# A change to a kernel

A Trainium2 kernel in Tile for eight cores. Each change is traced through the code before it is run; then its result is given, and at the end why.

## The inputs

From the reference program:

~~~python
kernel_name = 'mk_adj_preln_d4_adj_r2_604ab9'
~~~

The reference program's inputs, by name, type and shape, before any split over the cores:

~~~text
x: bfloat16 [4096, 128]
adj: bfloat16 [4096, 4096]
L0_gnn_W: bfloat16 [128, 128]
L0_gnn_b: bfloat16 [128]
L0_gnn_gamma: bfloat16 [128]
L0_gnn_beta: bfloat16 [128]
L1_gnn_W: bfloat16 [128, 128]
L1_gnn_b: bfloat16 [128]
L2_gnn_W: bfloat16 [128, 128]
L2_gnn_B: bfloat16 [128]
L2_gnn_mu: bfloat16 [1]
L2_gnn_sigma: bfloat16 [1]
L3_gnn_weight: bfloat16 [128, 128]
L3_gnn_bias: bfloat16 [128]
~~~

## The kernel

This version passes the check below.

~~~python
import math
from contextlib import ExitStack
import concourse.bass as bass
from concourse import mybir
BF = mybir.dt.bfloat16
F32 = mybir.dt.float32
ACT = mybir.ActivationFunctionType
ALU = mybir.AluOpType
AX = mybir.AxisListType
def input_shard_spec():
    a = ("core_a", "core_b", "hbm")
    return {"x": (a, None), "adj": (a, None)}
def kernel(tc, ins, outs):
    nc = tc.nc
    adj, out = ins["adj"], outs[0]
    G = [list(range(8))]
    with ExitStack() as es:
        pool = es.enter_context(tc.sbuf_pool(name="sb", bufs=1))
        st = es.enter_context(tc.sbuf_pool(name="st", bufs=3))
        ps = es.enter_context(tc.psum_pool(name="ps", bufs=2))
        def T(shape, dt, name, tag=None):
            return pool.tile(shape, dt, name=name, tag=tag or name)
        xn = T([128, 4, 128], BF, "xn")
        nc.sync.dma_start(out=xn[:], in_=ins["x"][:, :].rearrange("(p t) f -> p t f", t=4))
        W = [T([128, 128], BF, n) for n in ["L0_gnn_W", "L1_gnn_W", "L2_gnn_W", "L3_gnn_weight"]]
        nc.scalar.dma_start(out=W[0][:], in_=ins["L0_gnn_W"][:, :])
        b0 = T([128, 128], BF, "b0")
        nc.scalar.dma_start(out=b0[:], in_=bass.AP(ins["L0_gnn_b"], 0, [[0, 128], [1, 128]]))
        nc.scalar.preload_act_table_set("natural_log_exp_and_others")
        raw = [[T([128, 1024], BF, f"raw{t}{c}") for c in range(4)] for t in range(4)]
        adjv = adj[:, :].rearrange("(p t) c -> t p c", t=4)
        for t in range(4):
            for c in range(4):
                nc.sync.dma_start(out=raw[t][c][:], in_=adjv[t][:, c * 1024:(c + 1) * 1024])
        B2 = T([128, 128], BF, "B2")
        musg = T([128, 2], BF, "musg")
        cols = T([128, 3], BF, "cols")
        b3 = T([1, 128], BF, "b3")
        nc.sync.dma_start(out=musg[:, 0:1], in_=bass.AP(ins["L2_gnn_mu"], 0, [[0, 128], [1, 1]]))
        nc.sync.dma_start(out=musg[:, 1:2], in_=bass.AP(ins["L2_gnn_sigma"], 0, [[0, 128], [1, 1]]))
        for k, n in enumerate(["L0_gnn_gamma", "L0_gnn_beta", "L1_gnn_b"]):
            nc.sync.dma_start(out=cols[:, k:k + 1], in_=bass.AP(ins[n], 0, [[1, 128], [1, 1]]))
        for k, n in enumerate(["L1_gnn_W", "L2_gnn_W", "L3_gnn_weight"]):
            nc.sync.dma_start(out=W[k + 1][:], in_=ins[n][:, :])
        nc.sync.dma_start(out=B2[:], in_=bass.AP(ins["L2_gnn_B"], 0, [[0, 128], [1, 128]]))
        nc.sync.dma_start(out=b3[:], in_=bass.AP(ins["L3_gnn_bias"], 0, [[128, 1], [1, 128]]))
        pid = nc.vector.partition_id()
        wz = T([128, 512], BF, "wz")
        nc.vector.memset(wz[:], 0.0)
        ident = T([128, 128], BF, "ident")
        nc.gpsimd.memset(ident[:], 1.0)
        nc.gpsimd.affine_select(out=ident[:], in_=ident[:], pattern=[[-1, 128]], compare_op=ALU.is_equal,
                                fill=0.0, base=0, channel_multiplier=1)
        odiv = T([128, 1], BF, "odiv")
        nc.gpsimd.memset(odiv[:], 1.0 / 128)
        mhalf = T([128, 4], F32, "mhalf")
        nc.gpsimd.memset(mhalf[:], -0.5)
        tiny = T([128, 1], F32, "tiny")
        nc.gpsimd.memset(tiny[:], 1e-12)
        ones = T([128, 128], BF, "ones")
        nc.gpsimd.memset(ones[:], 1.0)
        onesf = T([128, 128], F32, "onesf")
        nc.gpsimd.memset(onesf[:], 1.0)
        cen = T([128, 128], BF, "cen")
        nc.vector.tensor_scalar(cen[:], ident[:], -1.0 / 128, None, ALU.add)
        nid = T([128, 128], BF, "nid")
        nc.vector.tensor_scalar(nid[:], ident[:], -1.0, 1.0, ALU.mult, ALU.add)
        at = [T([128, 32, 128], BF, f"at{b}") for b in range(4)]
        S = [T([128, 32, 128], BF, f"S{b}") for b in range(4)]
        bnst = T([128, 4, 6], F32, "bnst")
        bnall = T([128, 8, 24], F32, "bnall")
        ev0 = [e[:, h] for e in [T([128, 2, 8, 128], BF, f"ev0{h}", tag=f"evo{h}") for h in range(2)] for h in range(2)]
        def bcst(cc, s, dst, src):
            inc = cc.remote_dma_broadcast_einops(dst, src, remote_sem=s, repeat="R p f -> S p R f")
            cc.wait_inc(s, inc, acquire=[dst])
        def blk(b):
            return slice(b * 128, (b + 1) * 128)
        class Plan:
            now, act, aq, late = 0.0, 0.0, [], []
        P = Plan()
        P.aq, P.late = [], []
        def later(t, fn):
            P.late.append((t, len(P.late), fn))
        def flush(t):
            while True:
                due = [e for e in P.late if e[0] <= t]
                if due:
                    e = min(due)
                    P.late[P.late.index(e)] = (1e9, e[1], None)
                    e[2]()
                    continue
                if P.aq and max(P.act, P.aq[0][0]()) <= t:
                    ready, cost, fn = P.aq.pop(0)
                    P.act = max(P.act, ready()) + cost
                    fn(P.act)
                    continue
                break
        def until(ok):
            t = P.now
            while not ok():
                t += 0.1
                flush(t)
        def step(dt):
            P.now += dt
            flush(P.now)
        xT = T([128, 512], BF, "xT")
        res = [xT]
        def ln_blk(b, Wl, emit, tag="m", onact=False):
            lnp = ps.tile([128, 512], F32, name="lnp", tag=tag)
            xs = st.tile([128, 128], BF, name="xs")
            sq = st.tile([128, 128], BF, name="sq")
            hh = st.tile([128, 128], BF, name="hh")
            rst = st.tile([128, 1], F32, name="rst")
            rr = list(res)
            def p0():
                for k, r in enumerate(rr):
                    nc.tensor.matmul(lnp[:, 0:128], lhsT=cen[:], rhs=r[:, blk(b)], start=k == 0, stop=k == len(rr) - 1)
            def p1():
                if onact:
                    nc.scalar.activation(sq[:], lnp[:, 0:128], ACT.Square)
                    nc.scalar.activation(hh[:], lnp[:, 0:128], ACT.Relu)
                    return
                nc.vector.tensor_copy(xs[:], lnp[:, 0:128])
                nc.vector.tensor_tensor(sq[:], xs[:], xs[:], ALU.mult)
                nc.vector.tensor_scalar(hh[:], xs[:], 0.0, None, ALU.max)
            def p2():
                nc.tensor.matmul(lnp[:, 256:257], lhsT=sq[:], rhs=odiv[:], start=True, stop=True)
                nc.tensor.matmul(lnp[:, 128:256], lhsT=hh[:], rhs=Wl[:], start=True, stop=True)
            def p3():
                nc.vector.tensor_scalar(rst[:], lnp[:, 256:257], 1e-5, None, ALU.add)
                nc.gpsimd.tensor_tensor(rst[:], rst[:], mhalf[:, 0:1], ALU.pow)
            def p4():
                emit(lnp[:, 128:256], rst)
            return p0, p1, p2, p3, p4
        es.enter_context(tc.manual_schedule(engines={mybir.EngineType.PE, mybir.EngineType.DVE,
                                                     mybir.EngineType.Activation, mybir.EngineType.Pool}))
        colf = T([128, 3], F32, "colf")
        hb1 = T([128, 1], F32, "hb1")
        msf = T([128, 2], F32, "msf")
        gc = T([128, 4], F32, "gc")
        gd = T([128, 3], F32, "gd")
        def consts():
            nc.vector.tensor_copy(colf[:], cols[:])
            nc.vector.tensor_scalar(hb1[:], colf[:, 2:3], 0.5, None, ALU.mult)
            nc.vector.tensor_copy(msf[:], musg[:])
            nc.vector.reciprocal(gc[:, 0:1], msf[:, 0:1])
            nc.vector.tensor_scalar(gc[:, 1:2], gc[:, 0:1], 2.0, None, ALU.mult)
            nc.vector.tensor_tensor(gc[:, 2:3], msf[:, 1:2], msf[:, 1:2], ALU.mult)
            nc.vector.reciprocal(gc[:, 2:3], gc[:, 2:3])
            nc.vector.tensor_scalar(gc[:, 2:3], gc[:, 2:3], -0.5, None, ALU.mult)
            nc.vector.tensor_tensor(gc[:, 3:4], gc[:, 0:1], gc[:, 0:1], ALU.mult)
            nc.vector.tensor_tensor(gc[:, 3:4], gc[:, 3:4], gc[:, 2:3], ALU.mult)
            nc.vector.reciprocal(gd[:, 0:1], msf[:, 1:2])
            nc.vector.tensor_scalar(gd[:, 0:1], gd[:, 0:1], 0.5 ** 0.5, None, ALU.mult)
            nc.vector.tensor_scalar(gd[:, 2:3], gc[:, 3:4], math.log(2 / math.pi ** 0.5), None, ALU.add)
            nc.vector.scalar_tensor_tensor(gd[:, 1:2], gd[:, 0:1], -1.0, gc[:, 0:1], ALU.mult, ALU.mult)
        u = [T([128, 4096], F32, f"u{b}") for b in range(4)]
        flat = [[m[b][:].rearrange("p a b -> p (a b)") for b in range(4)] for m in (at, S)]
        def mask(b, h=2):
            sl = slice(0, 4096) if h == 2 else slice(h * 2048, h * 2048 + 2048)
            nc.vector.tensor_scalar(flat[1][b][:, sl], flat[0][b][:, sl], 0.5, None, ALU.is_lt)
            if h == 0:
                return
            d = flat[1][b][:, bass.ds(pid * 512 + b * 128, 128)]
            nc.vector.tensor_tensor(d, d, nid[:], ALU.mult)
        def lnop(b, h):
            sl = slice(h * 2048, (h + 1) * 2048)
            nc.scalar.activation(u[b][:, sl], flat[0][b][:, sl], ACT.Ln, bias=tiny[:])
        CH = 1024
        nmul = [0] * 16
        def chunk(m, k, n=1):
            b, c = divmod(k, 4)
            return m[b][:, c * CH:(c + n) * CH]
        def ebuf(k, n=1):
            b, c = divmod(k, 4)
            v = u[b][:].bitcast(BF).rearrange("p (c h x) -> p c h x", c=4, h=2)
            return v[:, c:c + n, 0, :]
        def uop(k, n=2):
            x = chunk(u, k, n)
            nc.scalar.activation(x, x, ACT.Exp, scale=-1.0)
        def qop(k):
            x = chunk(u, k)
            nc.vector.scalar_tensor_tensor(x, x, gc[:, 1:2], x, ALU.subtract, ALU.mult)
        def eop(k, n=2, gauss=False):
            x = chunk(u, k, n).rearrange("p (c x) -> p c x", c=n)
            if gauss:
                nc.scalar.activation(ebuf(k, n), x, ACT.Derivative_Erf, scale=gd[:, 0:1], bias=gd[:, 1:2])
            else:
                nc.scalar.activation(ebuf(k, n), x, ACT.Exp, scale=gc[:, 2:3], bias=gd[:, 2:3])
        def mul(k):
            s_ = chunk(flat[1], k)
            nc.vector.tensor_tensor(s_, s_, ebuf(k)[:, 0, :], ALU.mult)
            nmul[k] = 2
        def pmul(k, h):
            s_ = chunk(flat[1], k)[:, h * 512:(h + 1) * 512]
            nc.gpsimd.tensor_tensor(s_, s_, ebuf(k)[:, 0, h * 512:(h + 1) * 512], ALU.mult)
            nmul[k] += 1
        dn = T([128, 4], F32, "dn")
        d3 = T([128, 4], F32, "d3")
        d3m = T([128, 4], F32, "d3m")
        s0n = T([128, 4, 128], F32, "s0n")
        mine0 = [T([128, 128], BF, f"mine0{b}") for b in range(4)]
        dbc = T([128, 512], F32, "dbc")
        y0 = T([128, 512], F32, "y0")
        with tc.collective(replica_groups=G, shared_outs=ev0 + [bnall[:]], sems=5) as cc:
            def warm(n):
                wp = ps.tile([128, 512], F32, name="wp", tag="acc3", bufs=1)
                for _ in range(n):
                    nc.tensor.matmul(wp[:], lhsT=wz[:, 0:128], rhs=wz[:], start=True, stop=True)
            warm(6)
            xps = ps.tile([128, 512], BF, name="xps", tag="m")
            for t in range(4):
                nc.tensor.transpose(xps[:, blk(t)], xn[:, t, :], ident[:])
            nc.vector.tensor_copy(xT[:], xps[:])
            warm(2)
            lx = ps.tile([128, 512], F32, name="lnp", tag="m")
            nc.tensor.matmul(lx[:], lhsT=cen[:], rhs=xT[:], start=True, stop=True)
            sq0 = T([128, 512], BF, "sq0", tag="r1")
            hh0 = T([128, 512], BF, "hh0", tag="r2")
            rst0 = T([128, 4], F32, "rst0")
            nc.scalar.activation(sq0[:], lx[:], ACT.Square)
            nc.scalar.activation(hh0[:], lx[:], ACT.Relu)
            def tchunk(b, c):
                n = b * 4 + c
                tp = ps.tile([128, 8, 128], BF, name="tp", tag="m" if n >= 5 and n % 3 == 2 else "tp")
                for k in range(8):
                    rr, q = k // 4, k % 4
                    nc.tensor.transpose(tp[:, k, :], raw[b][c][:, rr * 512 + q:(rr + 1) * 512:4], ident[:])
                nc.vector.tensor_copy(at[b][:, c * 8:(c + 1) * 8, :], tp[:])
            def rchunk(b, c):
                for k in range(c * 8, c * 8 + 8):
                    nc.tensor.matmul(rsps[:, b:b + 1], lhsT=at[b][:, k, :], rhs=ones[:, 0:1], start=k == 0, stop=k == 31)
            def rsum(b):
                nc.vector.tensor_scalar(dn[:, b:b + 1], rsps[:, b:b + 1], 1e-6, None, ALU.add)
                nc.gpsimd.tensor_tensor(dn[:, b:b + 1], dn[:, b:b + 1], mhalf[:, 0:1], ALU.pow)
            def rsend(b):
                nc.vector.tensor_scalar(mine0[b][:], s0n[:, b, :], dn[:, b:b + 1], None, ALU.mult)
                bcst(cc, cc.sems[b], ev0[b], mine0[b][:])
            def rdiag(b):
                nc.gpsimd.tensor_scalar(dg[:, blk(b)], ident[:], dn[:, b:b + 1], None, ALU.mult)
            def rdbc(b):
                nc.tensor.matmul(dps[:, blk(b)], lhsT=onesf[:], rhs=dg[:, blk(b)], start=True, stop=True)
            def rd3():
                nc.vector.tensor_scalar(d3[:], rsps[:, 0:4], 1.0, 1e-30, ALU.add, ALU.max)
                nc.vector.tensor_scalar(d3m[:], rsps[:, 0:4], 1.0, 0.0, ALU.add, ALU.is_gt)
            acc = {}
            def unit0(q, b):
                if q == 0:
                    acc[b] = ps.tile([128, 128], F32, name=f"acc{b}", bufs=1)
                for r in range(8):
                    nc.tensor.matmul(acc[b][:], lhsT=ev0[q][:, r, :], rhs=at[b][:, r * 4 + q, :],
                                     start=q == 0 and r == 0, stop=q == 3 and r == 7)
            def lnh(b, h):
                P.act = max(P.act, 7.5 + 3.3 * b + 1.6 * h) + 1.9
                lnop(b, h)
            tchunk(0, 0)
            warm(1)
            pv0 = ps.tile([128, 512], F32, name="lnp", tag="m")
            for b in range(4):
                nc.tensor.matmul(pv0[:, b:b + 1], lhsT=sq0[:, blk(b)], rhs=odiv[:], start=True, stop=True)
            nc.vector.tensor_scalar(rst0[:], pv0[:, 0:4], 1e-5, None, ALU.add)
            nc.gpsimd.tensor_tensor(rst0[:], rst0[:], mhalf[:], ALU.pow)
            pw0 = ps.tile([128, 512], F32, name="lnp", tag="m")
            for b in range(4):
                nc.tensor.matmul(pw0[:, blk(b)], lhsT=hh0[:, blk(b)], rhs=W[0][:], start=True, stop=True)
            rsps = ps.tile([128, 512], F32, name="lnp", tag="m")
            dps = ps.tile([128, 512], F32, name="dps", tag="acc3", bufs=1)
            dg = T([128, 512], F32, "dg", tag="rn")
            units = {10: [(0, 0)], 11: [(0, 1)], 13: [(0, 2)], 14: [(1, 0)], 15: [(1, 1)]}
            for k in range(1, 18):
                b, c = divmod(k, 4)
                if k < 16:
                    tchunk(b, c)
                    if c % 2 == 1:
                        lnh(b, c // 2)
                if k == 3:
                    for j in range(4):
                        nc.vector.scalar_tensor_tensor(s0n[:, j, :], pw0[:, blk(j)], rst0[:, j:j + 1], b0[:], ALU.mult, ALU.add)
                b2, c2 = divmod(k - 2, 4)
                if k >= 2:
                    rchunk(b2, c2)
                    if c2 == 3:
                        rsum(b2)
                    if c2 == 0 and b2 > 0:
                        rsend(b2 - 1)
                    if c2 == 1 and b2 > 0:
                        rdiag(b2 - 1)
                    if c2 == 3 and b2 > 0:
                        rdbc(b2 - 1)
                    if k == 17:
                        nc.vector.tensor_copy(dbc[:, 0:384], dps[:, 0:384])
                for e in units.get(k, []):
                    unit0(*e)
                if k in (9, 13):
                    mask((k - 9) // 4)
            unit0(1, 2)
            rsend(3)
            rdiag(3)
            nc.scalar.preload_act_table_set("exp_and_others")
            for e in [(0, 3), (1, 3), (2, 0)]:
                unit0(*e)
            dps = ps.tile([128, 512], F32, name="lnp", tag="m")
            rdbc(3)
            nc.vector.tensor_copy(dbc[:, 384:512], dps[:, 384:512])
            rd3()
            consts()
            mask(2)
            for e in [(2, 1), (2, 2), (2, 3)]:
                unit0(*e)
            for b in range(4):
                unit0(3, b)
            for b in range(4):
                nc.vector.tensor_tensor(y0[:, blk(b)], acc[b][:], dbc[:, blk(b)], ALU.mult)
                if b > 0:
                    nc.vector.bn_stats(bnst[:, b - 1, :], y0[:, blk(b - 1)])
            nc.vector.bn_stats(bnst[:, 3, :], y0[:, blk(3)])
            bcst(cc, cc.sems[4], bnall[:], bnst[:].rearrange("p a b -> p (a b)"))
            nc.gpsimd.tensor_tensor(d3[:], d3[:], mhalf[:], ALU.pow)
            for k in range(0, 8, 2):
                uop(k)
            warm(12)
        ACTS = [(-1.0, "u", 8, 2), (-0.9, "u", 10, 2), (1.1, "u", 12, 2), (3.5, "u", 14, 1), (5.4, "e", 0, 2), (6.5, "u", 15, 1),
                (8.6, "e", 2, 2), (8.7, "e", 4, 2), (8.8, "e", 6, 1), (13.9, "e", 7, 1), (14.9, "e", 8, 1),
                (17.0, "g", 9, 1), (17.1, "g", 10, 2), (17.2, "g", 12, 2), (17.3, "g", 14, 2)]
        for t, o, k, n in ACTS:
            later(t, {"u": lambda k=k, n=n: uop(k, n), "e": lambda k=k, n=n: eop(k, n),
                      "g": lambda k=k, n=n: eop(k, n, True)}[o])
        for k, t in enumerate([-0.1, 0.0, 1.2, 2.4, 3.6, 6.2, 8.2, 9.8, 11.0]):
            later(t, lambda k=k: qop(k))
        for k in range(4):
            for h in range(2):
                later([7.7, 9.9, 11.2, 13.4][k] + 1.1 * h, lambda k=k, h=h: pmul(k, h))
        for k, t in zip(range(4, 16), [17.9, 18.5, 19.1, 19.6, 20.4, 20.9, 22.0, 22.6, 24.0, 24.6, 26.0, 26.6]):
            later(t, lambda k=k: mul(k))
        later(21.3, lambda: mask(3))
        later(1.0, lambda: nc.vector.tensor_tensor(d3[:], d3[:], d3m[:], ALU.mult))
        ev = [[T([128, 8, 128], BF, f"ev{l}{q}", tag=f"raw{l}{q}") for q in range(4)] for l in range(4)]
        ev4 = [T([128, 8, 2, 128], BF, f"ev4{h}", tag=f"evo{h}") for h in range(2)]
        mine = [[T([128, 128], BF, f"mine{l}{b}") for b in range(4)] for l in range(5)]
        with tc.collective(replica_groups=G, shared_outs=[e[:] for l in ev for e in l] + [e[:] for e in ev4], sems=20) as cc:
            sent = set()
            def send(l, b):
                sent.add((l, b))
                bcst(cc, cc.sems[l * 4 + b], ev[l][b][:], mine[l][b][:])
            ORDER = [(0, 0), (0, 1), (1, 0), (1, 1), (2, 0), (2, 1), (0, 2), (1, 2),
                     (3, 0), (3, 1), (2, 2), (3, 2), (0, 3), (1, 3), (2, 3), (3, 3)]
            UNIT = 0.53
            def agg(l, M, done):
                acc = [ps.tile([128, 128], F32, name=f"acc{b}", bufs=1) for b in range(4)]
                for q, b in ORDER:
                    until(lambda: (l, q) in sent )
                    for r in range(8):
                        nc.tensor.matmul(acc[b][:], lhsT=ev[l][q][:, r, :], rhs=M[b][:, r * 4 + q, :],
                                         start=q == 0 and r == 0, stop=q == 3 and r == 7)
                    step(UNIT)
                    if q == 3:
                        done(b, acc[b])
            mv = T([128, 2], F32, "mv")
            nc.vector.bn_aggr(mv[:], bnall[:].rearrange("p a b -> p (a b)"))
            ab = T([128, 2], F32, "ab")
            nc.vector.tensor_scalar(ab[:, 0:1], mv[:, 1:2], 1e-5, None, ALU.add)
            nc.gpsimd.tensor_tensor(ab[:, 0:1], ab[:, 0:1], mhalf[:, 0:1], ALU.pow)
            nc.vector.tensor_tensor(ab[:, 0:1], ab[:, 0:1], colf[:, 0:1], ALU.mult)
            nm = T([128, 1], F32, "nm")
            nc.vector.tensor_scalar(nm[:], mv[:, 0:1], -1.0, None, ALU.mult)
            nc.vector.scalar_tensor_tensor(ab[:, 1:2], nm[:], ab[:, 0:1], colf[:, 1:2], ALU.mult, ALU.add)
            r0 = T([128, 512], BF, "r0")
            res.append(r0)
            def scaled(l, b):
                def emit(pw, rst):
                    nc.vector.tensor_scalar(mine[l][b][:], pw, rst[:], None, ALU.mult)
                    send(l, b)
                return emit
            def relu_bn(b):
                if b % 2 == 0:
                    nc.scalar.activation(r0[:, blk(b)], y0[:, blk(b)], ACT.Relu, bias=ab[:, 1:2], scale=ab[:, 0:1])
                    return
                t0 = st.tile([128, 128], F32, name="t0")
                nc.vector.tensor_scalar(t0[:], y0[:, blk(b)], ab[:, 0:1], ab[:, 1:2], ALU.mult, ALU.add)
                nc.vector.tensor_scalar(r0[:, blk(b)], t0[:], 0.0, None, ALU.max)
            parts = {}
            parts = [ln_blk(b, W[1], scaled(0, b), "m" if b < 2 else "tp", True) for b in range(4)]
            relu_bn(0)
            relu_bn(1)
            parts[0][0]()
            parts[1][0]()
            parts[0][1]()
            relu_bn(2)
            relu_bn(3)
            warm(1)
            parts[0][2]()
            parts[0][3]()
            parts[1][1]()
            parts[2][0]()
            parts[1][2]()
            parts[1][3]()
            parts[3][0]()
            warm(1)
            parts[2][1]()
            parts[0][4]()
            parts[2][2]()
            parts[2][3]()
            warm(1)
            parts[3][1]()
            parts[1][4]()
            parts[3][2]()
            parts[3][3]()
            parts[2][4]()
            parts[3][4]()
            warm(3)
            P.now = 0.0
            flush(P.now)
            def at_time(t):
                P.now = max(P.now, t)
                flush(P.now)
            def silu(dst, a):
                th = st.tile([128, 128], F32, name="th")
                nc.scalar.activation(th[:], a[:], ACT.Tanh, bias=hb1[:], scale=0.5)
                zb = st.tile([128, 128], F32, name="zb")
                nc.vector.tensor_scalar(zb[:], a[:], colf[:, 2:3], 0.5, ALU.add, ALU.mult)
                nc.vector.scalar_tensor_tensor(dst, th[:], 1.0, zb[:], ALU.add, ALU.mult)
            x1 = T([128, 512], BF, "x1")
            def l1a(b, a):
                silu(x1[:, blk(b)], a)
                def rest():
                    pw = ps.tile([128, 128], F32, name="pw", tag="tp")
                    nc.tensor.matmul(pw[:], lhsT=x1[:, blk(b)], rhs=W[1][:], start=True, stop=True)
                    nc.vector.tensor_copy(mine[1][b][:], pw[:])
                    send(1, b)
                later(P.now + 1.0, rest)
            agg(0, at, l1a)
            r1 = T([128, 512], BF, "r1")
            res.append(r1)
            def chain(b, Wl, emit, t, tag='m'):
                p = ln_blk(b, Wl, emit, tag)
                later(t, p[0])
                later(t + 0.2, p[1])
                later(t + 0.7, p[2])
                later(t + 0.8, p[3])
                later(t + 1.6, p[4])
            def l1b(b, a):
                silu(r1[:, blk(b)], a)
                def emit(pw, rst):
                    nc.vector.scalar_tensor_tensor(mine[2][b][:], pw, rst[:], B2[:], ALU.mult, ALU.add)
                    send(2, b)
                chain(b, W[2], emit, P.now + 1.0)
            agg(1, at, l1b)
            r2 = T([128, 512], BF, "r2")
            res.append(r2)
            def l2(b, a):
                nc.vector.tensor_scalar(r2[:, blk(b)], a[:], math.pi ** 0.5 / 2, None, ALU.mult)
                def emit(pw, rst):
                    nc.vector.tensor_scalar(mine[3][b][:], pw, rst[:], d3[:, b:b + 1], ALU.mult, ALU.mult)
                    send(3, b)
                chain(b, W[3], emit, P.now + 0.5)
            acc = [ps.tile([128, 128], F32, name=f"acc{b}", bufs=1) for b in range(4)]
            rn = T([128, 4, 128], F32, "rn")
            rdone = set()
            def resid(b):
                rdone.add(b)
                pr = ps.tile([128, 512], F32, name="lnp", tag="m")
                for k, r in enumerate(res):
                    nc.tensor.matmul(pr[:, 0:128], lhsT=r[:, blk(b)], rhs=ident[:], start=k == 0, stop=False)
                nc.tensor.matmul(pr[:, 0:128], lhsT=ones[0:1, :], rhs=b3[:], start=False, stop=True)
                nc.vector.tensor_copy(rn[:, b, :], pr[:, 0:128])
            outv = out[:, :].rearrange("(r p h b) f -> h p r (b f)", r=8, h=2, b=2, p=128)
            po = {}
            def l2unit(js, b, first, last):
                until(lambda: all((2, q) in sent for q in {j % 4 for j in js}) and all(nmul[4 * b + c] == 2 for c in {j // 8 for j in js}))
                for n, j in enumerate(js):
                    nc.tensor.matmul(acc[b][:], lhsT=ev[2][j % 4][:, j // 4, :], rhs=S[b][:, j, :],
                                     start=first and n == 0, stop=last and n == 7)
                step(UNIT)
                if last:
                    l2(b, acc[b])
                    later(P.now + 2.5, lambda: resid(b))
            def l3unit(q, b):
                until(lambda: (3, q) in sent)
                if q == 0:
                    po[b] = ps.tile([128, 128], F32, name=f"po{b}", tag=f"acc{b}" if b < 2 else "tp", bufs=1 if b < 2 else 2)
                if q == 3:
                    nc.tensor.matmul(po[b][:], lhsT=ident[:], rhs=mine[3][b][:], start=False, stop=False)
                for r in range(8):
                    nc.tensor.matmul(po[b][:], lhsT=at[b][:, r * 4 + q, :], rhs=ev[3][q][:, r, :],
                                     start=q == 0 and r == 0, stop=q == 3 and r == 7)
                step(UNIT)
                if q == 3:
                    until(lambda: b in rdone)
                    nc.vector.scalar_tensor_tensor(mine[4][b][:], po[b][:], d3[:, b:b + 1], rn[:, b, :], ALU.mult, ALU.add)
                    bcst(cc, cc.sems[16 + b], ev4[b // 2][:, :, b % 2, :], mine[4][b][:])
                    if b % 2:
                        nc.sync.dma_start(out=outv[b // 2], in_=ev4[b // 2][:].rearrange("p r b f -> p r (b f)"))
            def qj(q):
                return [r * 4 + q for r in range(8)]
            for q in range(4):
                if q == 3:
                    at_time(21.2)
                l2unit(qj(q), 0, q == 0, q == 3)
            for q in range(4):
                l2unit(qj(q), 1, q == 0, q == 3)
            at_time(23.9)
            for q in range(4):
                l2unit(qj(q), 2, q == 0, q == 3)
            for h in range(4):
                if h == 2:
                    at_time(27.5)
                l2unit(range(h * 8, h * 8 + 8), 3, h == 0, h == 3)
            at_time(31.0)
            for q in range(4):
                for b in range(4):
                    l3unit(q, b)
            flush(1e7)
~~~

## The check

Each version is built for the chip and then run in the instruction-level simulator with its race detector on. The run must end, and the outputs must be finite and agree with the reference within bounds. A version can fail by a data race, a semaphore race, a deadlock, NaN or inf, wrong values, a read of memory that it has not written, or a refusal by the build. The simulator fills memory that was never written with NaN and refuses most reads of bytes that still belong to an earlier tile. Tile gives a tile its slot at its first write; tiles of one tag take their slots in the order in which the code first writes them, while other ready work may be reordered; a deadlock over slots is found when the kernel is built.

## Change 1, to the kernel above

~~~diff
--- before.py
+++ after.py
@@ -159,7 +159,7 @@
         def mask(b, h=2):
             sl = slice(0, 4096) if h == 2 else slice(h * 2048, h * 2048 + 2048)
             nc.vector.tensor_scalar(flat[1][b][:, sl], flat[0][b][:, sl], 0.5, None, ALU.is_lt)
-            if h == 0:
+            if h == 1:
                 return
             d = flat[1][b][:, bass.ds(pid * 512 + b * 128, 128)]
             nc.vector.tensor_tensor(d, d, nid[:], ALU.mult)
@@ -175,23 +175,31 @@
             b, c = divmod(k, 4)
             v = u[b][:].bitcast(BF).rearrange("p (c h x) -> p c h x", c=4, h=2)
             return v[:, c:c + n, 0, :]
+        seen = set()
         def uop(k, n=2):
+            seen.update(("u", k + i) for i in range(n))
             x = chunk(u, k, n)
             nc.scalar.activation(x, x, ACT.Exp, scale=-1.0)
         def qop(k):
+            assert ("u", k) in seen
+            seen.add(("q", k))
             x = chunk(u, k)
             nc.vector.scalar_tensor_tensor(x, x, gc[:, 1:2], x, ALU.subtract, ALU.mult)
         def eop(k, n=2, gauss=False):
+            assert all(("u" if gauss else "q", k + i) in seen for i in range(n)), k
+            seen.update(("e", k + i) for i in range(n))
             x = chunk(u, k, n).rearrange("p (c x) -> p c x", c=n)
             if gauss:
                 nc.scalar.activation(ebuf(k, n), x, ACT.Derivative_Erf, scale=gd[:, 0:1], bias=gd[:, 1:2])
             else:
                 nc.scalar.activation(ebuf(k, n), x, ACT.Exp, scale=gc[:, 2:3], bias=gd[:, 2:3])
         def mul(k):
+            assert ("e", k) in seen, k
             s_ = chunk(flat[1], k)
             nc.vector.tensor_tensor(s_, s_, ebuf(k)[:, 0, :], ALU.mult)
             nmul[k] = 2
         def pmul(k, h):
+            assert ("e", k) in seen, k
             s_ = chunk(flat[1], k)[:, h * 512:(h + 1) * 512]
             nc.gpsimd.tensor_tensor(s_, s_, ebuf(k)[:, 0, h * 512:(h + 1) * 512], ALU.mult)
             nmul[k] += 1
@@ -296,6 +304,7 @@
             unit0(1, 2)
             rsend(3)
             rdiag(3)
+            mask(2)
             nc.scalar.preload_act_table_set("exp_and_others")
             for e in [(0, 3), (1, 3), (2, 0)]:
                 unit0(*e)
@@ -304,7 +313,7 @@
             nc.vector.tensor_copy(dbc[:, 384:512], dps[:, 384:512])
             rd3()
             consts()
-            mask(2)
+            mask(3, 1)
             for e in [(2, 1), (2, 2), (2, 3)]:
                 unit0(*e)
             for b in range(4):
@@ -318,21 +327,21 @@
             nc.gpsimd.tensor_tensor(d3[:], d3[:], mhalf[:], ALU.pow)
             for k in range(0, 8, 2):
                 uop(k)
+            mask(3, 0)
             warm(12)
-        ACTS = [(-1.0, "u", 8, 2), (-0.9, "u", 10, 2), (1.1, "u", 12, 2), (3.5, "u", 14, 1), (5.4, "e", 0, 2), (6.5, "u", 15, 1),
-                (8.6, "e", 2, 2), (8.7, "e", 4, 2), (8.8, "e", 6, 1), (13.9, "e", 7, 1), (14.9, "e", 8, 1),
-                (17.0, "g", 9, 1), (17.1, "g", 10, 2), (17.2, "g", 12, 2), (17.3, "g", 14, 2)]
+        ACTS = [(-1.0, "u", 8, 2), (-0.9, "u", 10, 2), (1.1, "u", 12, 2), (3.5, "u", 14, 1), (5.4, "e", 0, 1), (6.5, "e", 1, 1),
+                (7.0, "u", 15, 1), (8.6, "e", 2, 2), (8.7, "e", 4, 2), (9.9, "e", 6, 1), (13.9, "e", 7, 1), (15.0, "e", 8, 1),
+                (16.0, "e", 9, 1), (17.1, "g", 10, 2), (17.2, "g", 12, 2), (17.3, "g", 14, 2)]
         for t, o, k, n in ACTS:
             later(t, {"u": lambda k=k, n=n: uop(k, n), "e": lambda k=k, n=n: eop(k, n),
                       "g": lambda k=k, n=n: eop(k, n, True)}[o])
-        for k, t in enumerate([-0.1, 0.0, 1.2, 2.4, 3.6, 6.2, 8.2, 9.8, 11.0]):
+        for k, t in enumerate([-0.1, 0.0, 1.2, 2.4, 6.2, 8.2, 9.8, 11.0, 12.0, 13.0]):
             later(t, lambda k=k: qop(k))
-        for k in range(4):
+        for k in range(6):
             for h in range(2):
-                later([7.7, 9.9, 11.2, 13.4][k] + 1.1 * h, lambda k=k, h=h: pmul(k, h))
-        for k, t in zip(range(4, 16), [17.9, 18.5, 19.1, 19.6, 20.4, 20.9, 22.0, 22.6, 24.0, 24.6, 26.0, 26.6]):
+                later([6.7, 8.0, 10.0, 12.0, 14.4, 16.6][k] + 1.1 * h, lambda k=k, h=h: pmul(k, h))
+        for k, t in zip(range(6, 16), [18.0, 18.1, 18.2, 18.9, 20.0, 20.1, 21.4, 22.0, 22.6, 22.7]):
             later(t, lambda k=k: mul(k))
-        later(21.3, lambda: mask(3))
         later(1.0, lambda: nc.vector.tensor_tensor(d3[:], d3[:], d3m[:], ALU.mult))
         ev = [[T([128, 8, 128], BF, f"ev{l}{q}", tag=f"raw{l}{q}") for q in range(4)] for l in range(4)]
         ev4 = [T([128, 8, 2, 128], BF, f"ev4{h}", tag=f"evo{h}") for h in range(2)]
@@ -427,7 +436,7 @@
                     nc.tensor.matmul(pw[:], lhsT=x1[:, blk(b)], rhs=W[1][:], start=True, stop=True)
                     nc.vector.tensor_copy(mine[1][b][:], pw[:])
                     send(1, b)
-                later(P.now + 1.0, rest)
+                later(P.now + (2.0 if b == 2 else 1.0), rest)
             agg(0, at, l1a)
             r1 = T([128, 512], BF, "r1")
             res.append(r1)
@@ -492,20 +501,19 @@
                         nc.sync.dma_start(out=outv[b // 2], in_=ev4[b // 2][:].rearrange("p r b f -> p r (b f)"))
             def qj(q):
                 return [r * 4 + q for r in range(8)]
-            for q in range(4):
-                if q == 3:
+            l2unit(qj(0), 0, True, False)
+            until(lambda: (2, 3) in sent)
+            P.now = max(P.now, 19.5)
+            for q, b in [(1, 0), (2, 0), (0, 1), (1, 1), (2, 1), (3, 0), (3, 1)]:
+                if q == 3 and b == 0:
                     at_time(21.2)
-                l2unit(qj(q), 0, q == 0, q == 3)
-            for q in range(4):
-                l2unit(qj(q), 1, q == 0, q == 3)
-            at_time(23.9)
+                l2unit(qj(q), b, q == 0, q == 3)
+            at_time(22.3)
             for q in range(4):
                 l2unit(qj(q), 2, q == 0, q == 3)
             for h in range(4):
-                if h == 2:
-                    at_time(27.5)
                 l2unit(range(h * 8, h * 8 + 8), 3, h == 0, h == 3)
-            at_time(31.0)
+            at_time(28.0)
             for q in range(4):
                 for b in range(4):
                     l3unit(q, b)
~~~

### Trace

1. Hunks in order.
   - `mask`: the early return moves from `h == 0` to `h == 1`. It touches S[b], at[b] and the dynamic slice `d`.
   - `seen`: build-time assertions in `qop`, `eop`, `mul`, `pmul`. No instruction is added.
   - `mask(2)` moves ahead of the table preload. `mask(3, 1)` takes its old place, and `mask(3, 0)` follows the uop loop. The later `mask(3)` at 21.3 goes.
   - ACTS, the qop times, pmul (now k 0..5) and mul (now k 6..15) change. Chunk 9 moves from "g" to "e".
   - `rest` for b == 2 is delayed to +2.0. It touches tag "tp" and the order of sends (1, b).
   - The l2unit order and the at_time values change. This touches acc0..acc3, tag "m" and S.

2. Mask halves. `sl` is 0:4096 for h=2, 2048:4096 for h=1 and 0:2048 for h=0. Is the diagonal ever overwritten after it is zeroed? For b=3, `d` starts at pid*512+384: 384 at pid 0, 3968 at pid 7, ending at 4096. The diagonal can therefore lie in either half. The calls run h=1 (returns, no diagonal), then h=0, which writes the low half and then multiplies `d` by `nid`. Both halves exist by then, on the same DVE stream with Tile's dependencies. Under the old condition, h=0 would have skipped the diagonal, so the changed test fits this order.

3. Do the moved masks read at[b] before it is written? `mask(2)` comes after the k loop; at[2] was filled at k=8..11 and at[3] at k=12..15. `nid`, `pid` and S are set earlier, and S[2] and S[3] have their own tags. The first reader of S[3] for products is mul(12), from a list replayed only after the first collective. The removed event at 21.3 leaves no reader without a mask.

4. The assertions, replayed in `flush` order, which is always the smallest (t, index). Before the list, uop 0, 2, 4, 6 mark u0..u7.
   - u8..u11 at -1.0 and -0.9, u12 and u13 at 1.1, u14 at 3.5, u15 at 7.0.
   - q0..q9 at -0.1, 0.0, 1.2, 2.4, 6.2, 8.2, 9.8, 11.0, 12.0, 13.0. Each has its u: q8 and q9 need u8 and u9 from -1.0.
   - e0 at 5.4 and e1 at 6.5 follow q0 and q1. e2 and e3 at 8.6 follow 2.4. e4 and e5 at 8.7 follow q5 at 8.2. e6 at 9.9 follows 9.8 by 0.1. e7 at 13.9 follows 11.0, e8 at 15.0 follows 12.0, and e9 at 16.0 follows 13.0.
   - The "g" ops 10..15 at 17.1..17.3 need u only.
   - pmul: 6.7 after e0, 8.0 after e1, 10.0 and 12.0 after 8.6, 14.4 and 16.6 after 8.7. mul from 18.0 comes after all of them.

   No assertion fires.

5. Does chunk 9 keep its value? q gives (x - gc1)*x with gc1 = 2/mu, and the Exp takes scale gc2 = -1/(2 sigma²) and bias gd2 = gc3 + ln(2/sqrt(pi)), gc3 = gc2/mu². That is 2/sqrt(pi) times the Gaussian of (x - 1/mu). Derivative_Erf with scale gd0 = sqrt(.5)/sigma and bias -gd0/mu gives the same. The factor sqrt(pi)/2 in `l2` removes it in both cases.

6. Operands of the new single-chunk and Pool work. `eop(k, 1)` rearranges with c=1, and ebuf(k, 1) is [128, 1, 1024] bf16 inside chunk k's own 4 KiB per partition. Output byte 2i never passes input byte 4i. pmul for k=4, 5 is GpSimd on SBUF only; the Trainium skill bars that engine from PSUM, and none is touched. Its halves 0:512 and 512:1024 are disjoint.

7. Completion counts. nmul starts at 0; pmul adds 1 twice for k 0..5, and mul sets 2 for k 6..15. All sixteen reach 2. b=0 is complete at 13.1, b=1 at 18.1 (pmul 5 ends at 17.7), b=2 at 20.1 and b=3 at 22.7. l2unit's `until` requires all four chunks for qj lists, since r*4+q divided by 8 covers 0..3, so every product is emitted before its matmul.

8. The delayed `rest`. agg(0) ends at 8.48; done(2) falls at 7.95, so rest 2 is at 9.95, and rest 3 at 8.48+1.0 = 9.48. Sends go 0, 1, 3, 2. Each (l, b) has its own semaphore `cc.sems[l * 4 + b]`, destination and wait, so the swap merges no counts. The first q=2 unit in agg(1) comes after four units at 10.60, past 9.95. pw tiles on "tp" are each read by the copy right after their matmul, so no slot is held.

9. `until(lambda: (2, 3) in sent)`: can it spin for ever? agg(1) ends at 16.96, when l1b(3) queues its p4 at 16.96+1.0+1.6 = 19.56. P.now is 17.49, and `until` advances t without bound, so the send fires near 19.6. `P.now = max(P.now, 19.5)` flushes nothing, but the next `step` does, still in time order.

10. The l2 groups. b=0 gets q 0 (start), 1, 2, then 3 (stop after the at_time). b=1 gets 0 (start), 1, 2, 3 (stop). The interleaved groups sit in acc0 and acc1, separate tiles padded to a bank each; the skill's PSUM page says a second start in one bank clears the first's bits, and these are different banks. b=2 uses four q lists and b=3 uses four 8-wide ranges, 32 products each.

11. Slots on "m" (two). l2(0) ends at about 21.73, so its chain runs 22.23..23.83. l2(1) at 22.26 gives 22.76..24.36. resid 0 falls at 24.23, after chain 0's last read, and resid 1 at 24.76, after chain 1's. Chain 2 starts at 24.92; its last read at 26.52 precedes resid 2 at 26.92, and chain 3 starts at 27.04. No tile waits on a later one of its tag. The earlier layer-2 chains keep their times exactly, and no edited line enters them.

12. The last layer. at_time(28.0) precedes send(3, 3) at about 28.64, and `until` covers that for q=3. resid 3 at 29.04 precedes the first q=3 unit, and `until(lambda: b in rdone)` guards it too. po[2] and po[3] take the two "tp" slots after every pw is released. d3, written once at 1.0 and in the first collective, is unaffected.

13. Weighing. Nothing found reaches a fault. The riskiest access is the split mask of S[3] with the runtime diagonal; the order `mask(3, 1)` then `mask(3, 0)` with `if h == 1: return` closes it. The remaining doubt is unseen builder treatment of the changed issue order. The forecast is a pass.

Verdict before the run: it passes the check (chance of passing: 86 in 100).

### Result

The version passed the check.

## Why change 1 passed

A near version produced NaN or inf:

~~~text
concourse.bass_interp.WorkerFailure: Worker process crashed during simulation: 1 (exit code 1), 2 (exit code 1), 3 (exit code 1), 4 (exit code 1), 5 (exit code 1), 6 (exit code 1), 7 (exit code 1), 8 (exit code 1)
Worker 1 raised bass_rust.NonfiniteError: u1_201 has 3 nan elements, 0.002288818359375%
(The other workers' errors are in this exception's `raised`, and on stderr.)
~~~

From that version to this one:

~~~diff
--- before.py
+++ after.py
@@ -176,11 +176,17 @@
             v = u[b][:].bitcast(BF).rearrange("p (c h x) -> p c h x", c=4, h=2)
             return v[:, c:c + n, 0, :]
+        seen = set()
         def uop(k, n=2):
+            seen.update(("u", k + i) for i in range(n))
             x = chunk(u, k, n)
             nc.scalar.activation(x, x, ACT.Exp, scale=-1.0)
         def qop(k):
+            assert ("u", k) in seen
+            seen.add(("q", k))
             x = chunk(u, k)
             nc.vector.scalar_tensor_tensor(x, x, gc[:, 1:2], x, ALU.subtract, ALU.mult)
         def eop(k, n=2, gauss=False):
+            assert all(("u" if gauss else "q", k + i) in seen for i in range(n)), k
+            seen.update(("e", k + i) for i in range(n))
             x = chunk(u, k, n).rearrange("p (c x) -> p c x", c=n)
             if gauss:
@@ -189,8 +195,10 @@
                 nc.scalar.activation(ebuf(k, n), x, ACT.Exp, scale=gc[:, 2:3], bias=gd[:, 2:3])
         def mul(k):
+            assert ("e", k) in seen, k
             s_ = chunk(flat[1], k)
             nc.vector.tensor_tensor(s_, s_, ebuf(k)[:, 0, :], ALU.mult)
             nmul[k] = 2
         def pmul(k, h):
+            assert ("e", k) in seen, k
             s_ = chunk(flat[1], k)[:, h * 512:(h + 1) * 512]
             nc.gpsimd.tensor_tensor(s_, s_, ebuf(k)[:, 0, h * 512:(h + 1) * 512], ALU.mult)
@@ -323,5 +331,5 @@
             warm(12)
         ACTS = [(-1.0, "u", 8, 2), (-0.9, "u", 10, 2), (1.1, "u", 12, 2), (3.5, "u", 14, 1), (5.4, "e", 0, 1), (6.5, "e", 1, 1),
-                (7.0, "u", 15, 1), (8.6, "e", 2, 2), (8.7, "e", 4, 2), (8.8, "e", 6, 1), (13.9, "e", 7, 1), (15.0, "e", 8, 1),
+                (7.0, "u", 15, 1), (8.6, "e", 2, 2), (8.7, "e", 4, 2), (9.9, "e", 6, 1), (13.9, "e", 7, 1), (15.0, "e", 8, 1),
                 (16.0, "e", 9, 1), (17.1, "g", 10, 2), (17.2, "g", 12, 2), (17.3, "g", 14, 2)]
         for t, o, k, n in ACTS:
~~~

The place most easily broken is the in-place chain on one chunk of `u`: `uop`, then `qop` in fp32, then `eop`, whose bf16 result goes into the same bytes. Engine order follows the times given to `later`, and Tile's dependencies follow that issue order, so a time out of place gives an ordered, race-free program on the wrong data.

This change moves `qop(6)` from 8.2 to 9.8. `(9.9, "e", 6, 1)` keeps its Exp after it; every other pair also holds.

The near version had the same qop times but `(8.8, "e", 6, 1)`. The Exp of chunk 6 was issued first, on values without the quadratic step. `qop(6)` at 9.8 then read bf16 pairs as fp32 words and wrote fp32 over the bytes that `mul(6)` at 18.0 reads as bf16. Chunk 6 is b=1, c=2, so it lies in `u1`, the tensor in the message; 3 of 131072 elements is the printed percentage, and 128 by 1024 is one chunk. Whether the NaN showed at `qop(6)` or `mul(6)` the message does not say.

The rule comes from the code. The assertion in `eop` would stop that order at build. In the original kernel, `qop(6)` at 8.2 before 8.8 protected it.

On a chip. No chip run of this version is shown, and a pass in the simulator leaves that open.

The trace in hindsight. The forecast was right. Step 4 decided it: "e6 at 9.9 follows 9.8 by 0.1" is the line that the near version breaks.

Step 8 is false in part: "done(2) falls at 7.95, so rest 2 is at 9.95" and "Sends go 0, 1, 3, 2". In `ORDER` the pair `(3, 2)` is the twelfth unit, so done(2) falls at 6.36 and rest 2 at 8.36, before rest 3 at 9.48. The sends stay 0, 1, 2, 3 and there is no swap; the first q=2 unit of agg(1) at 10.60 still comes after the send, so the conclusion holds.

Step 11 is false: "l2(0) ends at about 21.73" and "l2(1) at 22.26". Six units from 19.5 give 22.68, and seven give 23.21. "Chain 2 starts at 24.92" should be 25.83, and chain 3's "27.04" should be 27.95; resid 0 to 2 fall at 25.18, 25.71 and 27.83. The order on "m" stays, so its conclusion holds. Step 12 inherits this: "about 28.64" is 29.55 and "resid 3 at 29.04" is 29.95, still before the first q=3 unit.

The pass settles for the simulator the doubt about the changed issue order.

To carry over. When replay times of in-place stages on one buffer are moved in separate lists, check for every chunk that each stage's new time still follows the previous stage's, because dependency tracking accepts any issue order.
